# Finer-grained waits and a reordered final product in the closing MLP on the tensor engine

A Trainium2 kernel in raw Bass, reviewed for correctness before it was run.

## The reference

~~~python
import numpy as np
import jax
import jax.numpy as jnp
def _softmax(x, axis=-1):
    return jax.nn.softmax(x, axis=axis)
def _gelu(x):
    return jax.nn.gelu(x, approximate=True)
def _silu(x):
    return jax.nn.silu(x)
def _sigmoid(x):
    return jax.nn.sigmoid(x)
def _layernorm(x, axis=-1, eps=1e-05):
    m = jnp.mean(x, axis=axis, keepdims=True)
    v = jnp.var(x, axis=axis, keepdims=True)
    return (x - m) / jnp.sqrt(v + eps)
def _scatter_add(tgt, idx, src, axis=0):
    return tgt.at[idx].add(src)
def _segment_sum(src, seg, n):
    return jax.ops.segment_sum(src, seg, n)
kernel_name = 'mk_dlrm_tower_d1_rec_r8_22454a'
def setup_inputs(seed: int=0):
    np.random.seed(seed)
    _w = jnp.asarray
    def _rec_inputs():
        import jax
        import jax.numpy as jnp
        _tk = jax.random.key(seed)
        dense_ctx = jax.random.normal(jax.random.fold_in(_tk, 190), (1024, 16), jnp.float32)
        ids = jnp.stack([jax.random.randint(jax.random.fold_in(_tk, 200 + f), (1024,), 0, v, jnp.int32) for f, v in enumerate([12500, 125000, 12500, 12500, 1000, 1250, 1250, 1250, 125000, 1250, 1250, 1250, 1000, 1000, 12500, 1000, 1000, 125000, 1000, 1000, 12500, 12500, 1250, 1250, 1000, 12500, 125000, 12500, 12500, 1000, 1000, 125000])], axis=1)
        tbl_0 = 0.05 * jax.random.normal(jax.random.fold_in(_tk, 500 + 0), (12500, 16), jnp.float32)
        tbl_1 = 0.05 * jax.random.normal(jax.random.fold_in(_tk, 500 + 1), (125000, 16), jnp.float32)
        tbl_2 = 0.05 * jax.random.normal(jax.random.fold_in(_tk, 500 + 2), (12500, 16), jnp.float32)
        tbl_3 = 0.05 * jax.random.normal(jax.random.fold_in(_tk, 500 + 3), (12500, 16), jnp.float32)
        tbl_4 = 0.05 * jax.random.normal(jax.random.fold_in(_tk, 500 + 4), (1000, 16), jnp.float32)
        tbl_5 = 0.05 * jax.random.normal(jax.random.fold_in(_tk, 500 + 5), (1250, 16), jnp.float32)
        tbl_6 = 0.05 * jax.random.normal(jax.random.fold_in(_tk, 500 + 6), (1250, 16), jnp.float32)
        tbl_7 = 0.05 * jax.random.normal(jax.random.fold_in(_tk, 500 + 7), (1250, 16), jnp.float32)
        tbl_8 = 0.05 * jax.random.normal(jax.random.fold_in(_tk, 500 + 8), (125000, 16), jnp.float32)
        tbl_9 = 0.05 * jax.random.normal(jax.random.fold_in(_tk, 500 + 9), (1250, 16), jnp.float32)
        tbl_10 = 0.05 * jax.random.normal(jax.random.fold_in(_tk, 500 + 10), (1250, 16), jnp.float32)
        tbl_11 = 0.05 * jax.random.normal(jax.random.fold_in(_tk, 500 + 11), (1250, 16), jnp.float32)
        tbl_12 = 0.05 * jax.random.normal(jax.random.fold_in(_tk, 500 + 12), (1000, 16), jnp.float32)
        tbl_13 = 0.05 * jax.random.normal(jax.random.fold_in(_tk, 500 + 13), (1000, 16), jnp.float32)
        tbl_14 = 0.05 * jax.random.normal(jax.random.fold_in(_tk, 500 + 14), (12500, 16), jnp.float32)
        tbl_15 = 0.05 * jax.random.normal(jax.random.fold_in(_tk, 500 + 15), (1000, 16), jnp.float32)
        tbl_16 = 0.05 * jax.random.normal(jax.random.fold_in(_tk, 500 + 16), (1000, 16), jnp.float32)
        tbl_17 = 0.05 * jax.random.normal(jax.random.fold_in(_tk, 500 + 17), (125000, 16), jnp.float32)
        tbl_18 = 0.05 * jax.random.normal(jax.random.fold_in(_tk, 500 + 18), (1000, 16), jnp.float32)
        tbl_19 = 0.05 * jax.random.normal(jax.random.fold_in(_tk, 500 + 19), (1000, 16), jnp.float32)
        tbl_20 = 0.05 * jax.random.normal(jax.random.fold_in(_tk, 500 + 20), (12500, 16), jnp.float32)
        tbl_21 = 0.05 * jax.random.normal(jax.random.fold_in(_tk, 500 + 21), (12500, 16), jnp.float32)
        tbl_22 = 0.05 * jax.random.normal(jax.random.fold_in(_tk, 500 + 22), (1250, 16), jnp.float32)
        tbl_23 = 0.05 * jax.random.normal(jax.random.fold_in(_tk, 500 + 23), (1250, 16), jnp.float32)
        tbl_24 = 0.05 * jax.random.normal(jax.random.fold_in(_tk, 500 + 24), (1000, 16), jnp.float32)
        tbl_25 = 0.05 * jax.random.normal(jax.random.fold_in(_tk, 500 + 25), (12500, 16), jnp.float32)
        tbl_26 = 0.05 * jax.random.normal(jax.random.fold_in(_tk, 500 + 26), (125000, 16), jnp.float32)
        tbl_27 = 0.05 * jax.random.normal(jax.random.fold_in(_tk, 500 + 27), (12500, 16), jnp.float32)
        tbl_28 = 0.05 * jax.random.normal(jax.random.fold_in(_tk, 500 + 28), (12500, 16), jnp.float32)
        tbl_29 = 0.05 * jax.random.normal(jax.random.fold_in(_tk, 500 + 29), (1000, 16), jnp.float32)
        tbl_30 = 0.05 * jax.random.normal(jax.random.fold_in(_tk, 500 + 30), (1000, 16), jnp.float32)
        tbl_31 = 0.05 * jax.random.normal(jax.random.fold_in(_tk, 500 + 31), (125000, 16), jnp.float32)
        _rk = jax.random.fold_in(_tk, 7)
        W_top1 = 0.0693375 * jax.random.normal(jax.random.fold_in(_tk, 801), (208, 512), jnp.float32)
        W_top2 = 0.0441942 * jax.random.normal(jax.random.fold_in(_tk, 802), (512, 256), jnp.float32)
        W_top3 = 0.0625 * jax.random.normal(jax.random.fold_in(_tk, 803), (256, 1), jnp.float32)
        b_top1 = jnp.zeros((512,), jnp.float32)
        b_top2 = jnp.zeros((256,), jnp.float32)
        return (dense_ctx, ids, tbl_0, tbl_1, tbl_2, tbl_3, tbl_4, tbl_5, tbl_6, tbl_7, tbl_8, tbl_9, tbl_10, tbl_11, tbl_12, tbl_13, tbl_14, tbl_15, tbl_16, tbl_17, tbl_18, tbl_19, tbl_20, tbl_21, tbl_22, tbl_23, tbl_24, tbl_25, tbl_26, tbl_27, tbl_28, tbl_29, tbl_30, tbl_31, W_top1, b_top1, W_top2, b_top2, W_top3)
    dense_ctx, ids, tbl_0, tbl_1, tbl_2, tbl_3, tbl_4, tbl_5, tbl_6, tbl_7, tbl_8, tbl_9, tbl_10, tbl_11, tbl_12, tbl_13, tbl_14, tbl_15, tbl_16, tbl_17, tbl_18, tbl_19, tbl_20, tbl_21, tbl_22, tbl_23, tbl_24, tbl_25, tbl_26, tbl_27, tbl_28, tbl_29, tbl_30, tbl_31, W_top1, b_top1, W_top2, b_top2, W_top3 = _rec_inputs()
    def _L0_rec_setup():
        import jax, jax.numpy as jnp
        import numpy as np
        B, M, D = (2048, 32, 16)
        LAYERS = [64, 64, 64]
        key = jax.random.key(seed)
        ks = jax.random.split(key, 4)
        inp = {'embeddings': jax.random.normal(ks[0], (B, M, D), dtype=jnp.float32)}
        hk_1 = M
        for i, hk in enumerate(LAYERS):
            scale = (2.0 / (M * hk_1 + hk)) ** 0.5
            inp[f'W{i}'] = jax.random.normal(ks[i + 1], (M, hk_1, hk), dtype=jnp.float32) * scale
            hk_1 = hk
        return inp
    _L0_rec_all = _L0_rec_setup()
    _L0_rec_in = {k: v for k, v in _L0_rec_all.items() if k in ('W0', 'W1', 'W2')}
    del _L0_rec_all
    return {'dense_ctx': dense_ctx, 'ids': ids, 'tbl_0': tbl_0, 'tbl_1': tbl_1, 'tbl_2': tbl_2, 'tbl_3': tbl_3, 'tbl_4': tbl_4, 'tbl_5': tbl_5, 'tbl_6': tbl_6, 'tbl_7': tbl_7, 'tbl_8': tbl_8, 'tbl_9': tbl_9, 'tbl_10': tbl_10, 'tbl_11': tbl_11, 'tbl_12': tbl_12, 'tbl_13': tbl_13, 'tbl_14': tbl_14, 'tbl_15': tbl_15, 'tbl_16': tbl_16, 'tbl_17': tbl_17, 'tbl_18': tbl_18, 'tbl_19': tbl_19, 'tbl_20': tbl_20, 'tbl_21': tbl_21, 'tbl_22': tbl_22, 'tbl_23': tbl_23, 'tbl_24': tbl_24, 'tbl_25': tbl_25, 'tbl_26': tbl_26, 'tbl_27': tbl_27, 'tbl_28': tbl_28, 'tbl_29': tbl_29, 'tbl_30': tbl_30, 'tbl_31': tbl_31, 'W_top1': W_top1, 'b_top1': b_top1, 'W_top2': W_top2, 'b_top2': b_top2, 'W_top3': W_top3, 'L0_rec_W0': _L0_rec_in['W0'], 'L0_rec_W1': _L0_rec_in['W1'], 'L0_rec_W2': _L0_rec_in['W2']}
def reference(dense_ctx, ids, tbl_0, tbl_1, tbl_2, tbl_3, tbl_4, tbl_5, tbl_6, tbl_7, tbl_8, tbl_9, tbl_10, tbl_11, tbl_12, tbl_13, tbl_14, tbl_15, tbl_16, tbl_17, tbl_18, tbl_19, tbl_20, tbl_21, tbl_22, tbl_23, tbl_24, tbl_25, tbl_26, tbl_27, tbl_28, tbl_29, tbl_30, tbl_31, W_top1, b_top1, W_top2, b_top2, W_top3, L0_rec_W0, L0_rec_W1, L0_rec_W2):
    import jax
    import jax.numpy as jnp
    def _L0_rec_ref(embeddings, W0, W1, W2):
        import jax, jax.numpy as jnp
        import numpy as np
        B, M, D = (2048, 32, 16)
        LAYERS = [64, 64, 64]
        x0 = embeddings
        xk = x0
        outs = []
        for W in (W0, W1, W2):
            xk = jax.nn.relu(jnp.einsum('bmd,bhd,mhk->bkd', x0, xk, W))
            outs.append(jnp.sum(xk, axis=2))
        return jnp.concatenate(outs, axis=1)
    e = jnp.stack([tbl_0[ids[:, 0]], tbl_1[ids[:, 1]], tbl_2[ids[:, 2]], tbl_3[ids[:, 3]], tbl_4[ids[:, 4]], tbl_5[ids[:, 5]], tbl_6[ids[:, 6]], tbl_7[ids[:, 7]], tbl_8[ids[:, 8]], tbl_9[ids[:, 9]], tbl_10[ids[:, 10]], tbl_11[ids[:, 11]], tbl_12[ids[:, 12]], tbl_13[ids[:, 13]], tbl_14[ids[:, 14]], tbl_15[ids[:, 15]], tbl_16[ids[:, 16]], tbl_17[ids[:, 17]], tbl_18[ids[:, 18]], tbl_19[ids[:, 19]], tbl_20[ids[:, 20]], tbl_21[ids[:, 21]], tbl_22[ids[:, 22]], tbl_23[ids[:, 23]], tbl_24[ids[:, 24]], tbl_25[ids[:, 25]], tbl_26[ids[:, 26]], tbl_27[ids[:, 27]], tbl_28[ids[:, 28]], tbl_29[ids[:, 29]], tbl_30[ids[:, 30]], tbl_31[ids[:, 31]]], axis=1)
    z = _L0_rec_ref(e, L0_rec_W0, L0_rec_W1, L0_rec_W2)
    z = z.reshape(z.shape[0], -1)
    h = jnp.concatenate([z, dense_ctx], axis=1)
    h = jnp.maximum(h @ W_top1 + b_top1, 0.0)
    h = jnp.maximum(h @ W_top2 + b_top2, 0.0)
    y = h @ W_top3
    return y
_drawn_inputs = setup_inputs
def setup_inputs(seed=0):
    import zlib
    import numpy as np
    out = dict(_drawn_inputs(seed))
    spreads = {'b_top1': (0.0, 2.0), 'b_top2': (0.0, 0.8)}
    factors = {'tbl_0': 8.0,
     'tbl_1': 8.0,
     'tbl_2': 8.0,
     'tbl_3': 8.0,
     'tbl_4': 8.0,
     'tbl_5': 8.0,
     'tbl_6': 8.0,
     'tbl_7': 8.0,
     'tbl_8': 8.0,
     'tbl_9': 8.0,
     'tbl_10': 8.0,
     'tbl_11': 8.0,
     'tbl_12': 8.0,
     'tbl_13': 8.0,
     'tbl_14': 8.0,
     'tbl_15': 8.0,
     'tbl_16': 8.0,
     'tbl_17': 8.0,
     'tbl_18': 8.0,
     'tbl_19': 8.0,
     'tbl_20': 8.0,
     'tbl_21': 8.0,
     'tbl_22': 8.0,
     'tbl_23': 8.0,
     'tbl_24': 8.0,
     'tbl_25': 8.0,
     'tbl_26': 8.0,
     'tbl_27': 8.0,
     'tbl_28': 8.0,
     'tbl_29': 8.0,
     'tbl_30': 8.0,
     'tbl_31': 8.0,
     'L0_rec_W0': 3.465,
     'L0_rec_W1': 8.0,
     'L0_rec_W2': 8.0,
     'dense_ctx': 7.3}
    for name, (base, spread) in spreads.items():
        noise = np.random.default_rng([zlib.crc32(name.encode()), seed]).standard_normal(out[name].shape)
        drawn = base * np.exp(spread * noise) if base else spread * noise
        out[name] = jnp.asarray(drawn.astype(out[name].dtype))
    for name, factor in factors.items():
        out[name] = (out[name] * factor).astype(out[name].dtype)
    return out
~~~

## The kernel before

This version passed the check below.

~~~python
from contextlib import ExitStack
import concourse.bass as bass
from concourse import mybir
F32 = mybir.dt.float32
I32 = mybir.dt.int32
ALU = mybir.AluOpType
ACT = mybir.ActivationFunctionType
AX_X = mybir.AxisListType.X
P = 128
BATCH = 1024
FIELDS = 32
DIM = 16
HK = 64
LAYERS = 3
TILES = BATCH // P
PAIRS = 2 * TILES
D_CHUNK = 4
CHUNK = D_CHUNK * P
WIDE = 2 * CHUNK
ROWS = FIELDS * DIM
STEPS = FIELDS // 2
Q = P // FIELDS
FIRST_FIELD = 4
COPIED = FIELDS + STEPS
ROW_TILES = ROWS // P
F_TILE = FIELDS // ROW_TILES
KEPT = FIELDS + 3 * F_TILE
SHIFT_TILES = 4
POOL_STEPS = {(0, 1): (4, 9, 14), (0, 2): (5, 10, 15), (1, 1): (4, 9, 14), (1, 2): (4, 7, 10, 13, 15)}
POOL_STEPS_FIRST = {(0, 1): (), (0, 2): (6, 11), (1, 1): (4, 9, 14), (1, 2): (4, 7, 10, 13, 15)}
POOL_STEPS_LAST = {(0, 1): (3, 6, 9, 12), (0, 2): (4, 7, 10, 13), (1, 1): (3, 6, 9, 12, 15), (1, 2): (4, 7, 10, 13, 15)}
PHASES = tuple(POOL_STEPS)
DVE_RING, POOL_RING = 10, 2
GATHERED = {(0, 1): (0, 3, 3, 6), (0, 2): (0, 2, 2, 4), (1, 1): (0, 3, 3, 6), (1, 2): (0, 0, 0, 0, 0, 0)}
GATHERED_FIRST = {(0, 1): (16,), (0, 2): (0, 3, 3), (1, 1): (0, 3, 3, 4), (1, 2): (0, 0, 0, 0, 0, 0)}
L0_EARLY = {1: slice(0, 1)}
L0_LATE = slice(1, SHIFT_TILES)
BLOCK = STEPS // SHIFT_TILES
FIRST_STEP = {1: 0, 2: 2 * BLOCK}
NEAR_FIRST = 3
WARM_UP = 52
H1, H2 = 512, 256
HALF = 512
REST = HK + DIM
MLP_LOADS = 16 * 6
MLP_ORDER = [(layer, n, j) for n in range(BATCH // HALF) for layer, width in ((1, H1), (2, H2))
             for j in range(width // P)]
MLP_EARLY = H1 // P
def l0_order(p):
    return (0, 1, 2, 3) if isinstance(p, int) and p < NEAR_FIRST else (0, 2, 3, 1)
def of_tile(it, first, middle, last):
    if not isinstance(it, int):
        return middle
    return first if it == 0 else last if it >= TILES - 2 else middle
def pool_steps(it, h, layer):
    return of_tile(it, POOL_STEPS_FIRST, POOL_STEPS, POOL_STEPS_LAST)[h, layer]
def dve_steps(it, h, layer):
    return tuple(t for t in range(STEPS) if t not in pool_steps(it, h, layer))
def whole(steps, it):
    return sum(len(steps(it, *phase)) for phase in PHASES)
def made_before(steps, it, h, layer):
    in_tile = sum(len(steps(it, *phase)) for phase in PHASES[:PHASES.index((h, layer))])
    if isinstance(it, int):
        return sum(whole(steps, i) for i in range(it)) + in_tile
    return whole(steps, 1) * (it - 1) + (whole(steps, 0) + in_tile)
def ring_slot(steps, ring, it, h, layer, i):
    return (made_before(steps, it if isinstance(it, int) else 1, h, layer) + i) % ring
def dve_groups(it, h, layer):
    groups = []
    for i, t in enumerate(dve_steps(it, h, layer)):
        if (i >= 6 and len(groups[-1]) == 1 and groups[-1][0] == t - 1 and t % BLOCK
                and ring_slot(dve_steps, DVE_RING, it, h, layer, i)):
            groups[-1].append(t)
        else:
            groups.append([t])
    return groups
assert whole(dve_steps, 1) % DVE_RING == 0 and whole(pool_steps, 1) % POOL_RING == 0
assert all(sum(map(sum, gathered.values())) == FIELDS for gathered in (GATHERED, GATHERED_FIRST))
def cin_tower(nc, dense_ctx, ids, tables, w_top1, b_top1, w_top2, b_top2, w_top3,
              w0_ab, w0_ba, w0_diag, two_orders, w1, w2, ident, out):
    with ExitStack() as ctx:
        def sb(name, shape, dt=F32):
            return ctx.enter_context(nc.sbuf_tensor(name, shape, dt))
        def psum(name, shape):
            return ctx.enter_context(nc.psum_tensor(name, shape, F32))
        def sem(name):
            return ctx.enter_context(nc.semaphore(name))
        x0_rows = nc.dram_tensor("x0_rows", (TILES * KEPT, DIM * P), F32, kind="Internal").ap()
        x0_copies = nc.dram_tensor("x0_copies", (TILES * 2 * COPIED * Q, WIDE), F32, kind="Internal").ap()
        x0_wide = sb("x0_wide", [P, 6, BLOCK * WIDE])
        dve_ring = sb("dve_ring", [P, DVE_RING, WIDE])
        pool_ring = sb("pool_ring", [P, POOL_RING, WIDE])
        gathered = sb("gathered", [P, ROWS])
        x0_t = sb("x0_t", [P, ROW_TILES, P])
        x0_rot = sb("x0_rot", [P, WIDE])
        l0_tiles = sb("l0_tiles", [P, SHIFT_TILES, WIDE])
        x_sb = [sb(f"x_sb{l}", [P, WIDE]) for l in range(2)]
        layer_out = sb("layer_out", [P, LAYERS, 2, CHUNK])
        z_half = sb("z_half", [P, P])
        z_low = sb("z_low", [HK, P])
        features = sb("features", [P, 2, BATCH])
        w0_sb = sb("w0_sb", [P, SHIFT_TILES, HK])
        w0d_sb = sb("w0d_sb", [P, HK])
        w_sb = [sb(f"w_sb{l}", [P, STEPS, HK]) for l in (1, 2)]
        ident_sb = sb("ident_sb", [P, P])
        idx = sb("idx", [P, TILES, FIELDS], I32)
        acc = [psum(f"acc{i}", [P, CHUNK]) for i in range(2)]
        x_ps = [psum(f"x_ps{l}", [P, WIDE]) for l in range(2)]
        x0_rot_ps = psum("x0_rot_ps", [P, WIDE])
        gathered1 = pool_ring[:, 0, 0:ROWS]
        w0b_sb = pool_ring[:, 1, 0:SHIFT_TILES * HK].rearrange("p (t k) -> p t k", k=HK)
        two_orders_sb = pool_ring[:, 1, SHIFT_TILES * HK:SHIFT_TILES * (HK + 1)]
        dense = pool_ring[:, 1, CHUNK:CHUNK + TILES * DIM].rearrange("p (t f) -> p t f", f=DIM)
        free0 = x0_wide[:, 0:2, :].rearrange("p a n -> p (a n)")
        free1 = x0_wide[:, 2, :]
        taken = [0]
        def mlp(n, rows=P):
            taken[0] += n
            return free0[0:rows, taken[0] - n:taken[0]]
        wt1 = mlp(2 * H1).rearrange("p (c j) -> p c j", c=2)
        wt2 = mlp(H1 // P * H2).rearrange("p (c j) -> p c j", j=H2)
        wt3 = mlp(H2 // P)
        b1 = mlp(H1 // P)
        b2 = mlp(H2 // P)
        y_sb = mlp(BATCH, 1)
        h1 = l0_tiles
        h2 = free1[:, 0:H2 // P * BATCH].rearrange("p (c n) -> p c n", n=BATCH)
        mlp_banks = [bank[:, c * CHUNK:(c + 1) * CHUNK] for bank in (x0_rot_ps, *x_ps) for c in range(2)]
        weights = sem("weights")
        weights_b = sem("weights_b")
        w0_added = sem("w0_added")
        idx_loaded = sem("idx_loaded")
        idx_moved = sem("idx_moved")
        first_gathered = [sem(f"first_gathered{j}") for j in range(ROW_TILES)]
        tile1_gathered = sem("tile1_gathered")
        rows_gathered = sem("rows_gathered")
        turned_made = sem("turned_made")
        x0_t_made = sem("x0_t_made")
        x0_staged = sem("x0_staged")
        rot_loaded = sem("rot_loaded")
        x0_copied = [sem(f"x0_copied{h}") for h in range(2)]
        near_loaded = [sem(f"near_loaded{p}") for p in range(NEAR_FIRST)]
        far_loaded = sem("far_loaded")
        rot_ps_made = sem("rot_ps_made")
        squares_made = sem("squares_made")
        x0_loaded = [sem(f"x0_loaded{i}") for i in range(6)]
        l0_made = sem("l0_made")
        dve_made = sem("dve_made")
        dve_used = sem("dve_used")
        pool_made = sem("pool_made")
        pool_used = sem("pool_used")
        layer0_done = sem("layer0_done")
        x_ps_made = [sem(f"x_ps_made{l}") for l in range(2)]
        x_sb_made = [sem(f"x_sb_made{l}") for l in range(2)]
        layer_out_made = sem("layer_out_made")
        z_half_made = sem("z_half_made")
        z_low_made = sem("z_low_made")
        z_made = sem("z_made")
        dense_loaded = sem("dense_loaded")
        mlp_loaded = sem("mlp_loaded")
        dense_turned = sem("dense_turned")
        dense_made = sem("dense_made")
        mlp_done = sem("mlp_done")
        hidden_made = sem("hidden_made")
        y_made = sem("y_made")
        y_written = sem("y_written")
        def out_count(layer, p):
            if layer == 0:
                return 1 if isinstance(p, int) and p == 0 else 3 * p
            if isinstance(p, int) and p == PAIRS - 1:
                return 3 * p + (2 if layer == 1 else 3)
            return 3 * p + (2 if layer == 1 else 4)
        def wait_layer(eng, layer, it, h):
            last = STEPS - 1
            steps, used = (pool_steps, pool_used) if last in pool_steps(it, h, layer) else (dve_steps, dve_used)
            eng.wait_ge(used, made_before(steps, it, h, layer) + len(steps(it, h, layer)))
        def wait_first_step(eng, p, it, h, block):
            if isinstance(p, int) and p < NEAR_FIRST:
                eng.wait_ge(near_loaded[p], 16)
            else:
                eng.wait_ge(x0_loaded[block_slot(h, block)], block_loads(it, h, block))
        def block_slot(h, block):
            return 2 * h + block if block < 2 else 2 + block
        def block_loads(it, h, block):
            return 16 * (it + 1) if block < 2 else 16 * (2 * it + h + 1)
        def staged(tile):
            return 16 * (KEPT // F_TILE) + 32 * tile
        def copied(tile):
            return 16 * (KEPT // F_TILE + tile)
        def rows_of(tile):
            return x0_rows[bass.ts(tile, KEPT), :]
        def turned(j):
            first = j % 2 * CHUNK + j // 2 * P
            return x0_rot_ps[:, first:first + P]
        def step_at(layer, t):
            return (FIRST_STEP[layer] + t) % STEPS
        def x0_step(h, layer, t, width=1):
            t = step_at(layer, t)
            return x0_wide[:, block_slot(h, t // BLOCK), (t % BLOCK) * WIDE:(t % BLOCK + width) * WIDE]
        def iterations(eng, body):
            body(0)
            with eng.Fori(1, TILES - 2) as it:
                body(it)
            body(TILES - 2)
            body(TILES - 1)
        def there(it, ahead):
            return not isinstance(it, int) or it + ahead < TILES
        block = ctx.enter_context(nc.Block())
        @block.sync
        def _(sp):
            def stage(tile, first, src):
                rows = rows_of(tile).rearrange("f (d b) -> (f d) b", b=P).rearrange("(j p) b -> p j b", p=P)
                n = src[1] - src[0]
                sp.dma_start(rows[:, first:first + n, :], x0_t[:, src[0]:src[1], :]).then_inc(x0_staged, 16)
            def copy_rows(tile, h, first, last):
                src = rows_of(tile)[first:last, h * WIDE:(h + 1) * WIDE].unsqueeze(1).broadcast_to([last - first, Q, WIDE])
                dst = x0_copies[bass.ts(2 * tile + h, COPIED * Q), :].rearrange("(f q) n -> f q n", q=Q)
                sp.dma_start(dst[first - FIRST_FIELD:last - FIRST_FIELD], src).then_inc(x0_copied[h], 16)
            def stage_tile(tile):
                stage(tile, 0, (0, ROW_TILES))
                stage(tile, ROW_TILES, (0, KEPT // F_TILE - ROW_TILES))
            def copy_tile(tile, h):
                if h == 0:
                    sp.wait_ge(x0_staged, staged(tile))
                    sp.nop(nofuse=True)
                copy_rows(tile, h, FIRST_FIELD, FIRST_FIELD + COPIED)
            def load_steps(dst, tile, h, first, apart, sem):
                rows = x0_copies[bass.ts(2 * tile + h, COPIED * Q), :][first * Q:]
                row = rows.ap[0][0]
                src = bass.AP(rows.tensor, rows.offset,
                              [[row, P], [apart * Q * row, dst.ap[1][1]], list(rows.ap[1])])
                sp.dma_start(dst, src).then_inc(sem, 16)
            def load_block(tile, h, blk):
                slot = block_slot(h, blk)
                load_steps(x0_wide[:, slot, :].rearrange("p (t n) -> p t n", n=WIDE), tile, h, blk * BLOCK, 1,
                           x0_loaded[slot])
            def load_rot(tile, h):
                for q in range(Q):
                    rows = rows_of(tile)[Q - 1 - q:Q - 1 - q + FIELDS, h * WIDE:(h + 1) * WIDE]
                    sp.dma_start(x0_rot[q:P:Q, :], rows).then_inc(rot_loaded, 16)
            def load_near(tile, h):
                load_steps(x0_wide[:, 2 * h:2 * h + 2, 0:WIDE], tile, h, 0, BLOCK, near_loaded[2 * tile + h])
            def load_after_near(tile, h):
                for blk in range(2):
                    slot = block_slot(h, blk)
                    load_steps(x0_wide[:, slot, WIDE:].rearrange("p (t n) -> p t n", n=WIDE), tile, h, blk * BLOCK + 1, 1,
                               x0_loaded[slot])
            def load_far(tile, h):
                load_steps(l0_tiles[:, 2:4, :], tile, h, 2 * BLOCK, BLOCK, far_loaded)
            def block_read(it, h, blk):
                last = (BLOCK * blk - FIRST_STEP[2]) % STEPS + BLOCK
                def through(steps):
                    return made_before(steps, it, h, 2) + sum(t < last for t in steps(it, h, 2))
                sp.wait_ge(dve_made, through(dve_steps))
                sp.nop(nofuse=True)
                if not isinstance(it, int) or through(pool_steps) > 0:
                    sp.wait_ge(pool_made, through(pool_steps))
                    sp.nop(nofuse=True)
            def load_operands(tile, h, p):
                sp.wait_ge(x0_copied[h], copied(tile))
                sp.nop(nofuse=True)
                sp.wait_ge(layer0_done, p + 2)
                sp.nop(nofuse=True)
                load_far(tile, h)
                load_rot(tile, h)
            sp.dma_start(idx[:], ids.rearrange("(t p) f -> p t f", p=P)).then_inc(idx_loaded, 16)
            sp.dma_start(dense, dense_ctx.rearrange("(t p) f -> p t f", p=P)).then_inc(dense_loaded, 16)
            sp.dma_start(ident_sb[:], ident).then_inc(weights, 16)
            sp.dma_start(w0_sb[:], w0_ab).then_inc(weights, 16)
            sp.dma_start(w0d_sb[:], w0_diag).then_inc(weights, 16)
            sp.dma_start(w_sb[0][:], w1).then_inc(weights, 16)
            sp.dma_start(w_sb[1][:], w2).then_inc(weights, 16)
            sp.dma_start(two_orders_sb, two_orders).then_inc(weights_b, 16)
            sp.dma_start(w0b_sb[:], w0_ba).then_inc(weights_b, 16)
            parts = 0
            for j in range(ROW_TILES):
                sp.wait_ge(x0_t_made, j + 1)
                fields = [(j * F_TILE, j)] + ([(FIELDS + j * F_TILE, ROW_TILES + j)] if j < KEPT // F_TILE - ROW_TILES
                                              else [])
                for field, place in fields:
                    stage(0, place, (j, j + 1))
                    parts += 1
                sp.wait_ge(x0_staged, 16 * parts)
                for h in range(2):
                    for field, place in fields:
                        copy_rows(0, h, max(field, FIRST_FIELD), min(field + F_TILE, FIRST_FIELD + COPIED))
            load_rot(0, 0)
            sp.wait_ge(x0_copied[0], copied(0))
            load_near(0, 0)
            load_far(0, 0)
            load_after_near(0, 0)
            load_block(0, 0, 2)
            load_block(0, 0, 3)
            sp.wait_ge(x0_copied[1], copied(0))
            load_near(0, 1)
            sp.wait_ge(layer0_done, 1)
            load_rot(0, 1)
            load_far(0, 1)
            sp.wait_ge(tile1_gathered, 16 * FIELDS)
            load_after_near(0, 1)
            sp.wait_ge(x0_t_made, ROW_TILES + 1)
            stage_tile(1)
            def body(it):
                for h in range(2):
                    p = 2 * it + h
                    start = isinstance(it, int) and it + h == 0
                    if there(it, 1) and not start:
                        load_operands(it + 1, h, p)
                    for blk in (2, 3):
                        if h == 0 or there(it, 1):
                            block_read(it, h, blk)
                            load_block(it + h, 1 - h, blk)
                        if start and blk == 2:
                            copy_tile(1, 0)
                        if blk == 2 and h == 1 and there(it, 2):
                            sp.wait_ge(x0_t_made, ROW_TILES + it + 2)
                            sp.nop(nofuse=True)
                            stage_tile(it + 2)
                    if start:
                        load_operands(1, 0, 0)
                    if start:
                        block_read(0, 0, 1)
                        load_near(1, 0)
                        load_after_near(1, 0)
                    elif there(it, 1):
                        for blk in (0, 1):
                            block_read(it, h, blk)
                            load_block(it + 1, h, blk)
                    if start:
                        copy_tile(1, 1)
                    if h == 1 and there(it, 2):
                        copy_tile(it + 2, 0)
                        copy_tile(it + 2, 1)
            iterations(sp, body)
            block_read(TILES - 1, 0, 1)
            sp.dma_start(wt1[:, 0, :], w_top1[0:P, :]).then_inc(mlp_loaded, 16)
            sp.dma_start(wt1[0:REST, 1, :], w_top1[P:, :]).then_inc(mlp_loaded, 16)
            sp.dma_start(wt2, w_top2.rearrange("(c p) j -> p c j", p=P)).then_inc(mlp_loaded, 16)
            sp.dma_start(wt3, w_top3).then_inc(mlp_loaded, 16)
            sp.dma_start(b1, b_top1).then_inc(mlp_loaded, 16)
            sp.dma_start(b2, b_top2).then_inc(mlp_loaded, 16)
            sp.wait_ge(y_made, BATCH // HALF)
            sp.dma_start(out.rearrange("n a -> a n"), y_sb).then_inc(y_written, 16)
            sp.wait_ge(y_written, 16)
        @block.gpsimd
        def _(pool):
            def gather(slot, fields, into=gathered):
                for f in fields:
                    pool.indirect_dma_start(
                        into[:, f * DIM:(f + 1) * DIM], None, tables[f],
                        bass.IndirectOffsetOnAxis(ap=idx[:, slot, f:f + 1], axis=0)).then_inc(
                            (first_gathered[f * DIM // P], tile1_gathered, rows_gathered)[slot], 16)
            def phase(it, h, layer):
                p = 2 * it + h
                first = isinstance(it, int) and it == 0
                shares = of_tile(it, GATHERED_FIRST, GATHERED, None)
                def gather_share(i):
                    if shares and shares[h, layer][i]:
                        field = sum(sum(shares[phase]) for phase in PHASES[:PHASES.index((h, layer))])
                        field += sum(shares[h, layer][:i])
                        if field == 0 and first:
                            pool.wait_ge(turned_made, ROW_TILES)
                        elif field == 0:
                            pool.wait_ge(rows_gathered, 16 * FIELDS * it)
                            nc.gpsimd.tensor_copy(idx[:, 2:3, :], idx[:, bass.ds(it + 2, 1), :]).then_inc(idx_moved, 1)
                            pool.wait_ge(idx_moved, it)
                            pool.wait_ge(turned_made, ROW_TILES * (it + 2))
                            pool.nop(nofuse=True)
                        gather(2, range(field, field + shares[h, layer][i]))
                gather_share(0)
                for i, t in enumerate(pool_steps(it, h, layer)):
                    n = made_before(pool_steps, it, h, layer) + i
                    if i == 0:
                        pool.wait_ge(x_sb_made[layer - 1], 4 * p + 4)
                    if first and i == 0:
                        pool.wait_ge(turned_made, 2 * ROW_TILES)
                    if layer == 1:
                        pool.wait_ge(x0_loaded[block_slot(h, t // BLOCK)], block_loads(it, h, t // BLOCK))
                    if not isinstance(n, int) or n >= POOL_RING:
                        pool.wait_ge(pool_used, n - POOL_RING + 1)
                    slot = ring_slot(pool_steps, POOL_RING, it, h, layer, i)
                    nc.gpsimd.tensor_tensor(pool_ring[:, slot, :], x0_step(h, layer, t), x_sb[layer - 1][:],
                                            ALU.mult).then_inc(pool_made, 1)
                    gather_share(i + 1)
            pool.wait_ge(idx_loaded, 16)
            gather(0, range(FIELDS))
            pool.wait_ge(w0_added, 2)
            gather(1, range(FIELDS), into=gathered1)
            def body(it):
                for h, layer in PHASES:
                    phase(it, h, layer)
            iterations(pool, body)
        @block.scalar
        def _(act):
            def take_turned(tile):
                act.wait_ge(turned_made, ROW_TILES * (tile + 1))
                act.wait_ge(x0_staged, staged(tile - 1))
                if isinstance(tile, int) and tile == 1:
                    nc.scalar.copy(x0_t[:].rearrange("p j b -> p (j b)"), acc[0][:]).then_inc(x0_t_made, 1)
                else:
                    rows = x0_rot_ps[:].rearrange("p (k s b) -> p s k b", k=2, b=P)[:, 0:ROW_TILES // 2]
                    nc.scalar.copy(x0_t[:].rearrange("p (s k) b -> p s k b", k=2), rows).then_inc(x0_t_made, 1)
            def take_x0(p, it, h, tile):
                act.wait_ge(x0_t_made, ROW_TILES + tile)
                act.wait_ge(rot_loaded, 16 * Q * (p + 1))
                if not isinstance(p, int) or p > 0:
                    act.wait_ge(l0_made, SHIFT_TILES * p)
                nc.scalar.copy(x0_rot_ps[:], x0_rot[:]).then_inc(rot_ps_made, 1)
                act.wait_ge(rot_ps_made, p + 1)
                wait_first_step(act, p, it, h, 0)
                nc.scalar.activation(x0_rot[:], x0_step(h, 1, 0), ACT.Square,
                                     scale=Q ** -0.5).then_inc(squares_made, 1)
            def finish(layer, p, h, tile):
                a = acc[h]
                if layer == 0:
                    act.wait_ge(layer0_done, p + 1)
                else:
                    wait_layer(act, layer, tile, h)
                if layer < 2:
                    for c in range(2):
                        for half in range(2):
                            nc.scalar.activation(x_ps[layer][half * HK:(half + 1) * HK, c * CHUNK:(c + 1) * CHUNK],
                                                 a[c * HK:(c + 1) * HK, :], ACT.Relu).then_inc(x_ps_made[layer], 1)
                if not isinstance(tile, int) or tile > 0:
                    act.wait_ge(z_half_made, LAYERS * (tile - 1) + (layer + 1))
                nc.scalar.activation(layer_out[:, layer, h, :], a[:], ACT.Relu).then_inc(layer_out_made, 1)
                if layer < 2:
                    act.wait_ge(layer_out_made, out_count(layer, p))
                    for c in range(2):
                        for half in range(2):
                            nc.scalar.copy(x_sb[layer][half * HK:(half + 1) * HK, c * CHUNK:(c + 1) * CHUNK],
                                           layer_out[c * HK:(c + 1) * HK, layer, h, :]).then_inc(x_sb_made[layer], 1)
            def lower(layer, tile):
                act.wait_ge(z_half_made, LAYERS * tile + (layer + 1))
                if not isinstance(tile, int) or tile + layer > 0:
                    act.wait_ge(z_made, LAYERS * tile + layer)
                nc.scalar.copy(z_low[:], z_half[HK:P, :]).then_inc(z_low_made, 1)
            def hidden(i):
                layer, n, j = MLP_ORDER[i]
                bias, dst = ((b1, h1), (b2, h2))[layer - 1]
                act.wait_ge(mlp_done, i + 1)
                nc.scalar.activation(dst[:, j, n * HALF:(n + 1) * HALF], mlp_banks[i % len(mlp_banks)], ACT.Relu,
                                     bias=bias[:, j:j + 1]).then_inc(hidden_made, 1)
            act.wait_ge(dense_turned, 1)
            for c in range(2):
                nc.scalar.copy(features[HK:REST, 1, c * CHUNK:(c + 1) * CHUNK],
                               x0_rot_ps[0:DIM, c * CHUNK:(c + 1) * CHUNK]).then_inc(dense_made, 1)
            for j in range(ROW_TILES):
                act.wait_ge(turned_made, j + 1)
                nc.scalar.copy(x0_t[:, j, :], turned(j)).then_inc(x0_t_made, 1)
            take_x0(0, 0, 0, 0)
            finish(0, 0, 0, 0)
            def body(it):
                for h in range(2):
                    p = 2 * it + h
                    if h == 0 or there(it, 1):
                        start = isinstance(it, int) and it + h == 0
                        take_x0(p + 1, it + h, 1 - h, it if start or not there(it, 1) else it + 1)
                    finish(1, p, h, it)
                    if h == 1:
                        lower(0, it)
                    elif not (isinstance(it, int) and it == 0):
                        lower(2, it - 1)
                    if h == 0 and isinstance(it, int) and it == 0:
                        take_turned(1)
                    if h == 0:
                        finish(0, p + 1, 1, it)
                    elif there(it, 1):
                        finish(0, p + 1, 0, it + 1)
                    if h == 1 and there(it, 2):
                        take_turned(it + 2)
                    if h == 1 and not there(it, 1):
                        for i in range(MLP_EARLY):
                            hidden(i)
                    if h == 1:
                        lower(1, it)
                    finish(2, p, h, it)
            iterations(act, body)
            lower(2, TILES - 1)
            for i in range(MLP_EARLY, len(MLP_ORDER)):
                hidden(i)
            done = len(MLP_ORDER)
            for n in range(BATCH // HALF):
                done += 1
                act.wait_ge(mlp_done, done)
                nc.scalar.copy(y_sb[:, n * HALF:(n + 1) * HALF], acc[n][32 * n:32 * n + 1, :]).then_inc(y_made, 1)
        @block.vector
        def _(dve):
            def products(it, h, layer, between):
                p = 2 * it + h
                i = 0
                block_of_last = -1
                between = dict(between)
                for group in dve_groups(it, h, layer):
                    t, width = group[0], len(group)
                    if i == 0:
                        dve.wait_ge(x_ps_made[layer - 1], 4 * p + 4)
                    if layer == 1 and t // BLOCK > block_of_last:
                        block_of_last = t // BLOCK
                        dve.wait_ge(x0_loaded[block_slot(h, block_of_last)], block_loads(it, h, block_of_last))
                    n = made_before(dve_steps, it, h, layer) + (i + width - 1)
                    if not isinstance(n, int) or n >= DVE_RING:
                        dve.wait_ge(dve_used, n - DVE_RING + 1)
                    slot = ring_slot(dve_steps, DVE_RING, it, h, layer, i)
                    nc.vector.tensor_tensor(
                        dve_ring[:, slot:slot + width, :],
                        x0_step(h, layer, t, width).rearrange("p (s n) -> p s n", n=WIDE),
                        x_ps[layer - 1][:].unsqueeze(1).broadcast_to([P, width, WIDE]),
                        ALU.mult).then_inc(dve_made, width)
                    i += width
                    for first in sorted(between):
                        if first <= i:
                            between.pop(first)()
            def sum_over_d(layer, tile):
                dve.wait_ge(layer_out_made, out_count(layer, 2 * tile + 1))
                if not isinstance(tile, int) or tile + layer > 0:
                    dve.wait_ge(z_low_made, LAYERS * tile + layer)
                    dve.wait_ge(z_made, LAYERS * tile + layer)
                nc.vector.tensor_reduce(z_half[:],
                                        layer_out[:, layer].rearrange("p h (d b) -> p b (h d)", b=P),
                                        AX_X, ALU.add).then_inc(z_half_made, 1)
            def join_chunks(layer, tile):
                rows = slice(HK, P) if layer == 1 else slice(0, HK)
                dve.wait_ge(z_low_made, LAYERS * tile + (layer + 1))
                nc.vector.tensor_tensor(features[rows, layer // 2, bass.ts(tile, P)], z_half[0:HK, :],
                                        z_low[:], ALU.add).then_inc(z_made, 1)
            def l0_products(p, it, h, tiles):
                for t in tiles:
                    operand = l0_tiles[:, t, :]
                    if t == 0:
                        dve.wait_ge(rot_ps_made, p + 1)
                    if t < 2:
                        operand = x0_step(h, 1, BLOCK * t)
                        wait_first_step(dve, p, it, h, t)
                    if t == 0 and (not isinstance(p, int) or p > 0):
                        dve.wait_ge(layer0_done, p)
                    if t == 2:
                        dve.wait_ge(far_loaded, 16 * (p + 1))
                    nc.vector.tensor_tensor(l0_tiles[:, t, :], operand, x0_rot_ps[:], ALU.mult).then_inc(l0_made, 1)
            dve.wait_ge(weights, 80)
            dve.wait_ge(weights_b, 32)
            nc.vector.tensor_tensor(w0b_sb, w0b_sb, two_orders_sb.unsqueeze(2).broadcast_to([P, SHIFT_TILES, HK]),
                                    ALU.mult).then_inc(w0_added, 1)
            dve.wait_ge(w0_added, 1)
            nc.vector.tensor_tensor(w0_sb[:], w0_sb[:], w0b_sb, ALU.add).then_inc(w0_added, 1)
            l0_products(0, 0, 0, l0_order(0))
            def body(it):
                first = isinstance(it, int) and it == 0
                for h in range(2):
                    p = 2 * it + h
                    ahead = h == 0 or there(it, 1)
                    products(it, h, 1, {len(dve_steps(it, h, 1)) - i: lambda part=tiles: l0_products(p + 1, it + h, 1 - h, l0_order(p + 1)[part])
                                        for i, tiles in L0_EARLY.items()} if ahead else {})
                    if h == 1:
                        sum_over_d(0, it)
                    elif not first:
                        sum_over_d(2, it - 1)
                    if ahead:
                        l0_products(p + 1, it + h, 1 - h, l0_order(p + 1)[L0_LATE])
                    if h == 1:
                        products(it, h, 2, {3: lambda: join_chunks(0, it), 6: lambda: sum_over_d(1, it),
                                            10: lambda: join_chunks(1, it)})
                    else:
                        products(it, h, 2, {} if first else {3: lambda: join_chunks(2, it - 1)})
            iterations(dve, body)
            sum_over_d(2, TILES - 1)
            join_chunks(2, TILES - 1)
        @block.tensor
        def _(pe):
            def turn(place, rows, j):
                nc.tensor.transpose(place, rows[:, j * P:(j + 1) * P], ident_sb[:]).then_inc(turned_made, 1)
            def turn_tile(tile, p):
                pe.wait_ge(rows_gathered, 16 * FIELDS * (tile - 1))
                pe.wait_ge(l0_made, SHIFT_TILES * (p + 2))
                for j in range(ROW_TILES):
                    turn(turned(j), gathered, j)
            def turn_tile1():
                pe.wait_ge(tile1_gathered, 16 * FIELDS)
                pe.wait_ge(layer_out_made, out_count(1, 0))
                for j in range(ROW_TILES):
                    turn(acc[0][:, j * P:(j + 1) * P], gathered1, j)
            def layer0(p, h):
                if not isinstance(p, int) or p > 1:
                    pe.wait_ge(layer_out_made, 3 * p - 2)
                for i, t in enumerate(l0_order(p)):
                    if i == SHIFT_TILES - 1 and isinstance(p, int) and p == 1:
                        turn_tile1()
                    pe.wait_ge(l0_made, SHIFT_TILES * p + i + 1)
                    for c in range(2):
                        nc.tensor.matmul(acc[h][c * HK:(c + 1) * HK, :], w0_sb[:, t, :],
                                                l0_tiles[:, t, c * CHUNK:(c + 1) * CHUNK], start=(i == 0), stop=False)
                pe.wait_ge(squares_made, p + 1)
                for c in range(2):
                    last = nc.tensor.matmul(acc[h][c * HK:(c + 1) * HK, :], w0d_sb[:],
                                            x0_rot[:, c * CHUNK:(c + 1) * CHUNK], start=False, stop=True)
                last.then_inc(layer0_done, 1)
            def contract(it, h, layer, between):
                p = 2 * it + h
                pe.wait_ge(layer_out_made, out_count(layer - 1, p))
                i_dve = i_pool = 0
                groups = dve_groups(it, h, layer)
                starts = {group[0]: len(group) for group in groups}
                ends = {group[-1]: len(group) for group in groups}
                for t in range(STEPS):
                    if t in pool_steps(it, h, layer):
                        pe.wait_ge(pool_made, made_before(pool_steps, it, h, layer) + i_pool + 1)
                        tile = pool_ring[:, ring_slot(pool_steps, POOL_RING, it, h, layer, i_pool), :]
                        used, n_used = pool_used, 1
                        i_pool += 1
                    else:
                        if t in starts:
                            pe.wait_ge(dve_made, made_before(dve_steps, it, h, layer) + (i_dve + starts[t]))
                        tile = dve_ring[:, ring_slot(dve_steps, DVE_RING, it, h, layer, i_dve), :]
                        used, n_used = dve_used, ends.get(t, 0)
                        i_dve += 1
                    for c in range(2):
                        last = nc.tensor.matmul(acc[h][c * HK:(c + 1) * HK, :], w_sb[layer - 1][:, step_at(layer, t), :],
                                                tile[:, c * CHUNK:(c + 1) * CHUNK],
                                                start=(t == 0), stop=(t == STEPS - 1))
                    if n_used:
                        last.then_inc(used, n_used)
                    if t in between:
                        between[t]()
            def mlp_product(i):
                layer, n, j = MLP_ORDER[i]
                cols, out_cols = slice(n * HALF, (n + 1) * HALF), slice(j * P, (j + 1) * P)
                bank = mlp_banks[i % len(mlp_banks)]
                if i == 0:
                    pe.wait_ge(mlp_loaded, MLP_LOADS)
                if layer == 1 and j == 0:
                    pe.wait_ge(z_made, LAYERS * HALF // P * (n + 1))
                if layer == 2 and j == 0:
                    pe.wait_ge(hidden_made, i)
                elif i >= len(mlp_banks):
                    pe.wait_ge(hidden_made, i - len(mlp_banks) + 1)
                if layer == 1:
                    nc.tensor.matmul(bank, wt1[:, 0, out_cols], features[:, 0, cols], start=True, stop=False)
                    last = nc.tensor.matmul(bank, wt1[0:REST, 1, out_cols], features[0:REST, 1, cols],
                                            start=False, stop=True)
                else:
                    for c in range(H1 // P):
                        last = nc.tensor.matmul(bank, wt2[:, c, out_cols], h1[:, c, cols],
                                                start=(c == 0), stop=(c == H1 // P - 1))
                last.then_inc(mlp_done, 1)
            pe.wait_ge(dense_loaded, 16)
            pe.wait_ge(weights, 80)
            for t in range(TILES):
                last = nc.tensor.matmul(x0_rot_ps[0:DIM, t * P:(t + 1) * P],
                                        dense[:, t, :], ident_sb[:], start=True, stop=True)
            last.then_inc(dense_turned, 1)
            pe.wait_ge(dense_made, 2)
            for j in range(ROW_TILES):
                pe.wait_ge(first_gathered[j], 16 * FIELDS // ROW_TILES)
                if j >= 2:
                    pe.wait_ge(x0_t_made, j - 1)
                turn(turned(j), gathered, j)
            for _ in range(WARM_UP):
                nc.tensor.matmul(acc[1][:, 0:P], ident_sb[:], ident_sb[:], start=True, stop=True)
            pe.wait_ge(w0_added, 2)
            layer0(0, 0)
            def body(it):
                for h in range(2):
                    p = 2 * it + h
                    ahead = h == 0 or there(it, 1)
                    contract(it, h, 1, {})
                    if ahead:
                        layer0(p + 1, 1 - h)
                    else:
                        for i in range(MLP_EARLY):
                            mlp_product(i)
                    if isinstance(it, int) and it + h == 0:
                        pe.wait_ge(x0_t_made, ROW_TILES + 1)
                    contract(it, h, 2, {3: lambda: turn_tile(it + 2, p)} if h == 1 and there(it, 2) else {})
            iterations(pe, body)
            for i in range(MLP_EARLY, len(MLP_ORDER)):
                mlp_product(i)
            pe.wait_ge(hidden_made, len(MLP_ORDER))
            for c in range(H2 // P):
                for n in range(BATCH // HALF):
                    last = nc.tensor.matmul(acc[n][32 * n:32 * n + 1, :], wt3[:, c:c + 1],
                                            h2[:, c, n * HALF:(n + 1) * HALF],
                                            start=(c == 0), stop=(c == H2 // P - 1))
                    if c == H2 // P - 1:
                        last.then_inc(mlp_done, 1)
def kernel(**inputs):
    import numpy as np
    import concourse.bacc as bacc
    from concourse.bass_utils import run_bass_kernel_spmd
    w0 = np.asarray(inputs["L0_rec_W0"])
    p, t = np.meshgrid(np.arange(P), np.arange(SHIFT_TILES), indexing="ij")
    m, q = p // Q, p % Q
    a = (m + Q - 1 - q) % FIELDS
    b = (m + BLOCK * t + FIRST_FIELD) % FIELDS
    square = (np.arange(P) // Q + FIRST_FIELD) % FIELDS
    arrays = {"w0_ab": w0[a, b], "w0_ba": w0[b, a], "w0_diag": w0[square, square],
              "two_orders": (BLOCK * t + 1 + q != FIELDS // 2).astype(np.float32),
              "ident": np.eye(P, dtype=np.float32)}
    for name in ("b_top1", "b_top2", "W_top3"):
        arrays[name] = np.asarray(inputs[name]).reshape(-1, P).T
    for name in ["dense_ctx", "ids", "W_top1", "W_top2"] + \
            [f"tbl_{f}" for f in range(FIELDS)]:
        arrays[name] = np.asarray(inputs[name])
    p, step = np.meshgrid(np.arange(P), np.arange(STEPS), indexing="ij")
    for layer in (1, 2):
        arrays[f"w{layer}"] = np.asarray(inputs[f"L0_rec_W{layer}"])[(p // Q + step + FIRST_FIELD) % FIELDS, p % HK]
    nc = bacc.Bacc("TRN2", target_bir_lowering=False, num_devices=1)
    ap, feed = {}, {}
    for name, value in arrays.items():
        feed[f"in_{name}"] = np.ascontiguousarray(value)
        ap[name] = nc.dram_tensor(f"in_{name}", value.shape, mybir.dt.from_np(value.dtype), kind="ExternalInput").ap()
    out = nc.dram_tensor("out_y", (BATCH, 1), F32, kind="ExternalOutput").ap()
    cin_tower(nc, ap["dense_ctx"], ap["ids"], [ap[f"tbl_{f}"] for f in range(FIELDS)], ap["W_top1"], ap["b_top1"],
              ap["W_top2"], ap["b_top2"], ap["W_top3"], ap["w0_ab"], ap["w0_ba"], ap["w0_diag"], ap["two_orders"],
              ap["w1"], ap["w2"], ap["ident"], out)
    result = run_bass_kernel_spmd(nc, [feed], core_ids=[0])
    return result.results[0]["out_y"]
~~~

## The change

The tail of the kernel is a three-layer MLP. The tensor engine fills PSUM banks, and the scalar engine evacuates them through Relu into `h1` and `h2`. The change lets a second-layer product start as soon as the first slice of `h1` is ready, by waiting for each contraction slice just before the matmul that reads it. It also turns the final `W_top3` product around so that the batch half is the outer loop. The first half can then finish while the scalar engine is still evacuating the second half's hidden units.

~~~diff
--- before.py
+++ after.py
@@ -628,18 +628,18 @@
                 if i == 0:
                     pe.wait_ge(mlp_loaded, MLP_LOADS)
                 if layer == 1 and j == 0:
                     pe.wait_ge(z_made, LAYERS * HALF // P * (n + 1))
-                if layer == 2 and j == 0:
-                    pe.wait_ge(hidden_made, i)
-                elif i >= len(mlp_banks):
+                if i >= len(mlp_banks):
                     pe.wait_ge(hidden_made, i - len(mlp_banks) + 1)
                 if layer == 1:
                     nc.tensor.matmul(bank, wt1[:, 0, out_cols], features[:, 0, cols], start=True, stop=False)
                     last = nc.tensor.matmul(bank, wt1[0:REST, 1, out_cols], features[0:REST, 1, cols],
                                             start=False, stop=True)
                 else:
                     for c in range(H1 // P):
+                        if j == 0:
+                            pe.wait_ge(hidden_made, i - H1 // P + c + 1)
                         last = nc.tensor.matmul(bank, wt2[:, c, out_cols], h1[:, c, cols],
                                                 start=(c == 0), stop=(c == H1 // P - 1))
                 last.then_inc(mlp_done, 1)
             pe.wait_ge(dense_loaded, 16)
@@ -673,16 +673,15 @@
                     contract(it, h, 2, {3: lambda: turn_tile(it + 2, p)} if h == 1 and there(it, 2) else {})
             iterations(pe, body)
             for i in range(MLP_EARLY, len(MLP_ORDER)):
                 mlp_product(i)
-            pe.wait_ge(hidden_made, len(MLP_ORDER))
-            for c in range(H2 // P):
-                for n in range(BATCH // HALF):
+            for n in range(BATCH // HALF):
+                for c in range(H2 // P):
+                    pe.wait_ge(hidden_made, MLP_ORDER.index((2, n, c)) + 1)
                     last = nc.tensor.matmul(acc[n][32 * n:32 * n + 1, :], wt3[:, c:c + 1],
                                             h2[:, c, n * HALF:(n + 1) * HALF],
                                             start=(c == 0), stop=(c == H2 // P - 1))
-                    if c == H2 // P - 1:
-                        last.then_inc(mlp_done, 1)
+                last.then_inc(mlp_done, 1)
 def kernel(**inputs):
     import numpy as np
     import concourse.bacc as bacc
     from concourse.bass_utils import run_bass_kernel_spmd
~~~

## The check

The check is the build for the chip, then a run in the instruction-level simulator with its race detector on. The run must end, and the outputs must be finite and agree with the reference within bounds. The ways it can end:

A. it passes
B. a data race: two accesses to the same memory (SBUF, PSUM or DRAM) that nothing orders, a PSUM bank conflict among them
C. a semaphore race: a wait that different increments can meet, or an increment or clear that is not ordered with a wait and can change what the wait sees
D. deadlock or hang: instructions wait on each other for ever, whether the build finds the cycle, the simulator stops, or the run times out
E. NaN or inf turns up in an output or on the way
F. wrong values: finite, but they differ from the reference by more than the check allows
G. a read of memory that was never written or still holds another tile's data, or an access out of bounds
H. the build refuses the kernel: no space, an operand or instruction that the hardware rules do not allow, or a check of the builder such as low-precision accumulation
I. the chip stops the program with an error

## The review, before the run

`MLP_ORDER` has twelve entries. Indices 0–3 are layer 1 of half 0, 4–5 are layer 2 of half 0, 6–9 are layer 1 of half 1, and 10–11 are layer 2 of half 1. `hidden(i)` runs in this order on the scalar engine alone, so `hidden_made >= k` means that `hidden(0)` to `hidden(k-1)` are done.

**Waits on `h1`.** The new wait is `i - H1 // P + c + 1`, used when `j == 0`.
- For i = 4 it gives 1, 2, 3, 4 for c = 0..3. `h1[:, c, 0:512]` is written by `hidden(c)`, so this is exact.
- For i = 10 it gives 7, 8, 9, 10, and the writers are `hidden(6..9)`, also exact.
- i = 5 and i = 11 have no wait on `h1`. They follow c = 3 of the previous product in program order, so all four slices are known to be written.
- While slice c is read, the scalar engine writes other slices of `h1`, which are disjoint bytes. Half 1 uses columns 512:1024.

**PSUM bank reuse.** The old `elif` exempted i = 10 because its stronger wait covered the bank. Now `if i >= len(mlp_banks)` applies to every i ≥ 6. The values are 1, 2, 3, 4, 5, 6 for i = 6..11, which is the evacuation of product i − 6 each time.

**First use of banks 4 and 5 (`x_ps[1]`).** i = 4 may now begin at `hidden_made >= 1`. The earlier reader is the vector engine's `products(7, 1, 2)`. `contract(7, 1, 2)` has already waited for all its `dve_made` counts, so those reads are finished. The scalar writes to `x_ps[1]` precede them through `x_ps_made[1]`. Evacuations still running at that point read banks 1–3, so no bank is shared.

**`h2` over `x0_wide` slot 2.** `hidden(4)` waits for `mlp_done >= 5`, which follows the last `contract`. That `contract` waited for every vector and Pool product of the last phase. This ordering is unchanged.

**Final product.** `MLP_ORDER.index((2, n, c)) + 1` gives 5, 6, 11, 12, matching the writers `hidden(4)`, `hidden(5)`, `hidden(10)` and `hidden(11)`.
- `acc[0]` was last read by `finish(2, 14, 0, 7)` and `acc[1]` by `finish(2, 15, 1, 7)`. Both precede `hidden(4)` on the scalar engine, so a wait of 5 or more covers them.
- The half 0 matmuls can now overlap `hidden(10)` and `hidden(11)`. Those read `x_ps[1]` and write `h2` columns 512:1024. The matmuls write `acc[0]` and read `h2` columns 0:512.
- The skill's PSUM page makes bank × quadrant the unit of collision, and these banks differ. The scalar copy of `acc[0]` may overlap matmuls into `acc[1]`, which are also separate banks.

**`mlp_done` counts.** Twelve products give 12. `last.then_inc(mlp_done, 1)` sits in the n loop, after both c, so half 0 gives 13 and half 1 gives 14. The scalar engine waits for 13 and then 14. All increments come from one in-order engine, so running ahead of the wait for 12 is harmless.

**Deadlock.** Products 4 and 5 need hidden 0–3, which are issued in the last tile's body. Product 6 needs `z_made >= 24`, and `lower(2, TILES - 1)` precedes `hidden(4)`. The half 1 waits of 11 and 12 need only `mlp_done` 11 and 12. No cycle exists.

**Accumulation and numerics.** Each group keeps `start=(c == 0)` and its order over c, so sums are unchanged. Waits inside a group already occur in `layer0` and `contract`. Grouping by n opens one group at a time.

**Least trusted place.** At i = 10, two waits on `hidden_made` (5, then 7) stand back to back before one matmul. The second implies the first, so this is redundant rather than wrong. The remaining doubt is only how the builder folds them.

Chances: A 95%, B 2%, C 0.5%, D 0.5%, E 0.3%, F 0.7%, G 0.4%, H 0.5%, I 0.1%.

Forecast: A.

## The result

The version passed the check.

## Which parts matter

Each of these was run through the same check:

- the change without its part at lines 632 to 634 (from `if layer == 2 and j == 0:`) of the kernel before: passed the check
- the change without its part at lines 683 to 684 (from `if c == H2 // P - 1:`) of the kernel before: passed the check

## Why

The change keeps every value; it moves waits, the order of the final matmuls and one increment, so the argument is mainly about counts on `hidden_made` and `mlp_done`.

**`h1` slices.** Only the scalar engine raises `hidden_made`, and it runs `hidden(i)` in the order of `MLP_ORDER`. The line `pe.wait_ge(hidden_made, i - H1 // P + c + 1)` gives 1 to 4 for product 4 and 7 to 10 for product 10. Slice c of the half is written by `hidden(c)` and `hidden(6 + c)`, so each wait names exactly its writer.

Products 5 and 11 skip the wait because `j` is 1. They rest on the preceding product on the same engine, which has already waited for slice 3. Without the final `+ 1`, product 10 would wait for 6 at c = 0 and could read columns 512:1024 of slice 0 before `hidden(6)` wrote them. Not run.

**Bank reuse.** `if i >= len(mlp_banks)` asks products 6 to 11 for 1 to 6, the evacuation of the product six places earlier in the same bank. Product 10 needs 5 here and at least 7 in its inner loop, so its bank wait is redundant.

The run without the part at lines 632 to 634 keeps the old branch, with its full wait before each layer-2 `j == 0` product, and passes. Both the strict and the relaxed form are therefore accepted, and the relaxation is not needed for correctness.

**First use of the last two banks.** The first wait of product 4 asks only for a `hidden_made` of 1. Its bank lies in `x_ps[1]`, last read by the vector engine's layer-2 products. `contract` waits for all of those through `dve_made`, and it precedes product 4 in the tensor program. That `contract` also needs the vector product that follows `join_chunks(1, 7)`, which waits for `lower(1, 7)`, and that call follows `hidden(3)` in the scalar program. So `hidden(0)` to `hidden(3)` have run before product 4, and its waits of 1 to 4 are met on arrival. At product 10 the evacuations that can still be open, `hidden(7)` to `hidden(9)`, read banks 1 to 3 of `mlp_banks`, and product 10 writes bank 4.

**The final product.** `MLP_ORDER.index((2, n, c)) + 1` gives 5 and 6 for half 0, and 11 and 12 for half 1. By this point product 10 has already made the tensor engine wait for 10, so the first two waits are met on arrival. Any gain in this loop comes from half 0 no longer waiting for 11 and 12, and from the first matmul of half 1 no longer waiting for 12.

The waits of 11 and 12 do real work: without them, half 1 could read `h2` before `hidden(10)` and `hidden(11)` wrote it. Not run.

`acc[0]` and `acc[1]` are free, since both `finish(2, ...)` calls of the last tile precede `hidden(4)` in the scalar program. `acc[0]`, `acc[1]` and `x_ps[1]` occupy different banks, so the scalar engine can evacuate while the tensor engine fills the other half.

**`mlp_done`.** Twelve products give 12. `last.then_inc(mlp_done, 1)` stands after the c loop and inside the n loop, giving 13 and then 14, which match the scalar engine's two waits.

The run without the part at lines 683 to 684 keeps the increment under `if c == H2 // P - 1:` and passes. In the new nest both forms raise the count once per half. Inside the c loop with no condition, the count would reach 13 before half 0 was fully summed. Outside the n loop it would stop at 13, and the scalar wait for 14 would never be met. Neither was run.

**Numerics.** Each accumulation still runs over c in order with `start=(c == 0)`, so no sum changes.

The evidence does not settle how much time the change saves. No run shown removes the inner wait or the waits of the final loop.

## On a chip

The simulator pass does not show how the new overlap of scalar evacuations and tensor writes behaves on a chip, and no chip run is shown. The Trainium skill's page on PSUM makes bank × quadrant the unit of collision; by the code, the overlapping accesses named above use different banks, so none is expected.

## The review in hindsight

The review was right, and its deciding step was to list the twelve entries of `MLP_ORDER` and evaluate every wait: 1 to 4, 7 to 10, and 5, 6, 11, 12, each against its writer. It also placed the increment of `mlp_done` in the correct loop and counted to 14.

The place it trusted least, the back-to-back waits of 5 and 7 at product 10, proved harmless. The run that kept the old branch, which also places a wait of 10 directly before the inner wait of 7 at that product, passed too.

One thing it left out is that the tensor engine has already waited for 10 when it reaches the final loop, so the waits of 5 and 6 never hold anything back. It also took the evacuations from banks 1 to 3 as possibly still running at product 4, although the chain through `join_chunks(1, 7)` has already finished them. Neither affects its conclusion; they only show where the useful overlap lies.

## What to carry to other kernels

When one broad wait is split into a wait per slice, evaluate each new count against the single writer of that slice. Then check that operations left without a wait follow, on the same engine, one that did wait. When a loop nest is turned around, recount the increments at their new indentation. When an `if`/`elif` of waits is separated, confirm that every buffer either branch protected is still covered.
